# A change to a kernel

A Trainium2 kernel in Tile for eight cores. Each change is traced through the code before it is run; then its result is given, and at the end why.

## The inputs

From the reference program:

~~~python
kernel_name = 'mk_cond_resid_d2_seqx_r2_08221c'
~~~

The reference program's inputs, by name, type and shape, before any split over the cores:

~~~text
x: bfloat16 [4, 1024, 1024]
cond_2048: bfloat16 [4, 1024]
L0_cond_W_emb: bfloat16 [1024, 2048]
L0_cond_b_emb: bfloat16 [2048]
L0_cond_g_norm: bfloat16 [1024]
L0_cond_W_qkv: bfloat16 [1024, 3072]
L0_cond_g_q: bfloat16 [64]
L0_cond_g_k: bfloat16 [64]
L0_cond_W_out: bfloat16 [1024, 1024]
L1_cond_b: bfloat16 [1024]
~~~

## The kernel

This version passes the check below.

~~~python
import concourse.bass as bass
import concourse.tile as tile
from concourse import mybir
from concourse.libnrt import PhysicalAddress, get_dma_mask_from_physical, logical_to_physical_core_id
from concourse.masks import make_identity
BF = mybir.dt.bfloat16
F32 = mybir.dt.float32
A = mybir.AluOpType
AF = mybir.ActivationFunctionType
POOL = mybir.EngineType.Pool
SP = mybir.EngineType.SP
ALL = ("core_a", "core_b", "hbm")
PAIR = ("core_a", "core_b")
def input_shard_spec():
    return {
        "x": (PAIR, None, None),
        "L0_cond_W_emb": (None, ALL),
        "L0_cond_W_out": (None, "hbm"),
        "L1_cond_b": ("hbm",),
    }
def _target(arm, r):
    base = arm.logical - arm.logical % 8
    phys = logical_to_physical_core_id(base + r, arm.node_id_4)
    pa = PhysicalAddress.from_phys(phys, node_id=arm.node_id_4)
    return pa, get_dma_mask_from_physical(arm.pa.phys, phys)
def kernel(tc, ins, outs):
    nc = tc.nc
    x, cond = ins["x"], ins["cond_2048"]
    We, be = ins["L0_cond_W_emb"], ins["L0_cond_b_emb"]
    gn, Wqkv = ins["L0_cond_g_norm"], ins["L0_cond_W_qkv"]
    gq, gk = ins["L0_cond_g_q"], ins["L0_cond_g_k"]
    Wo, b1 = ins["L0_cond_W_out"], ins["L1_cond_b"]
    out = outs[0]
    pieces = [(0, 2), (256, 2), (512, 2), (768, 1), (896, 1)]
    gath0 = nc.dram_tensor("gath0", [128, 7, 2, 512], BF, kind="Internal")
    qb = [(0, 256), (256, 256), (512, 256), (768, 128), (896, 128)]
    sq_blk = [(0, 512), (512, 256), (768, 128), (896, 128)]
    trips = [(0, 0, 4), (1, 0, 4), (2, 0, 4), (3, 0, 4), (4, 0, 3), (4, 3, 4)]
    pid = nc.partition_id()
    half = pid & 1
    ENG = mybir.EngineType
    with (
        tc.sbuf_pool(name="sb", bufs=1) as sb,
        tc.sbuf_pool(name="wk", bufs=2) as wk,
        tc.sbuf_pool(name="pt", bufs=3) as pt,
        tc.psum_pool(name="psS", bufs=2) as psS,
        tc.psum_pool(name="psA", bufs=4) as psA,
        tc.manual_schedule(engines={ENG.PE, ENG.Activation, ENG.DVE, ENG.Pool, ENG.SP}),
    ):
        ident = sb.tile([128, 128], BF, name="ident")
        rows = [sb.tile([128, 128], BF, name=f"rows{i}") for i in range(2)]
        We_s = wk.tile([128, 8, 256], BF, name="We_s", tag="We", bufs=1)
        xt = [sb.tile([128, 1024], BF, name=f"xt{i}") for i in range(8)]
        Wall = wk.tile([128, 6, 8, 256], BF, name="Wall", tag="W", bufs=1)
        W_s = [[Wall[:, 2 * i + j] for j in range(2)] for i in range(2)]
        Wv = Wall[:, 4:6].rearrange("p a k c -> p (a k c)").rearrange("p (k c) -> p k c", k=8)
        Wo_s = [sb.tile([128, 4, 512], BF, name=f"Wo{i}") for i in range(2)]
        b1_s = sb.tile([128, 512], BF, name="b1_s")
        oT = [sb.tile([128, 4, n], BF, name=f"oT{i}") for i, (_, n) in enumerate(qb)]
        peer = [sb.tile([128, p1 - p0, qb[b][1]], BF, name=f"peer{i}") for i, (b, p0, p1) in enumerate(trips)]
        ssr = sb.tile([128, 8, 2], F32, name="ssr")
        ost = [None, None] + [sb.tile([128, n, 512], BF, name=f"ost{i + 2}") for i, (_, n) in enumerate(pieces[2:])]
        for t in rows:
            nc.vector.memset(t[:], 0.0)
        nc.scalar.dma_start(out=rows[0][0:32, :], in_=cond[:, :].rearrange("b (k c) -> (b k) c", c=128))
        nc.scalar.preload_act_table_set("natural_log_exp_and_others")
        nc.sync.dma_start(out=We_s[:], in_=We[:, :].rearrange("(k p) c -> p k c", p=128))
        nc.scalar.dma_start(out=rows[1][0:16, :], in_=be[:].rearrange("(r c) -> r c", c=128))
        nc.scalar.dma_start(out=rows[1][16:24, :], in_=gn[:].rearrange("(r c) -> r c", c=128))
        for w, g in enumerate((gq, gk)):
            nc.scalar.dma_start(
                out=rows[1][24 + w : 25 + w, :].rearrange("a (d c) -> a d c", d=2),
                in_=g[:].rearrange("(a d c) -> a d c", a=1, d=1).broadcast_to([1, 2, 64]),
            )
        xr = x[0, :, :].rearrange("(n p) d -> p n d", p=128)
        Wr = Wqkv[:, :].rearrange("(k p) c -> p k c", p=128)
        for i in range(4):
            nc.sync.dma_start(out=xt[i][:], in_=xr[:, i, :])
        for w in (1, 0):
            nc.sync.dma_start(out=W_s[w][0][:], in_=Wr[:, :, bass.ds(half * 512 + 1024 * w, 256)])
        for i in range(4, 8):
            nc.sync.dma_start(out=xt[i][:], in_=xr[:, i, :])
        nc.sync.dma_start(out=Wv[:], in_=Wr[:, :, bass.ds(half * 512 + 2048, 512)])
        for w in range(2):
            nc.sync.dma_start(out=W_s[w][1][:], in_=Wr[:, :, bass.ds(half * 512 + 1024 * w + 256, 256)])
        nc.sync.dma_start(
            out=Wo_s[0][:], in_=Wo[bass.ds(half * 512, 512), :].rearrange("(k p) c -> p k c", p=128)
        )
        nc.sync.dma_start(
            out=Wo_s[1][:], in_=Wo[bass.ds(512 - half * 512, 512), :].rearrange("(k p) c -> p k c", p=128)
        )
        nc.sync.dma_start(out=b1_s[:], in_=b1[:].rearrange("(a c) -> a c", a=1).broadcast_to([128, 512]))
        make_identity(nc, ident[:])
        e6 = sb.tile([128, 1], F32, name="e6")
        nc.vector.memset(e6[:], 1e-6)
        with tc.collective(
            replica_groups=[list(range(8))],
            shared_outs=[ssr[:]],
            sems=1,
        ) as cc:
            cps = psA.tile([128, 128], BF, name="cps", tag="acc")
            nc.tensor.transpose(cps[:], rows[0][:], ident[:])
            condT = sb.tile([128, 8, 4], BF, name="condT")
            nc.vector.tensor_copy(condT[:], cps[:, 0:32].rearrange("p (b k) -> p k b", b=4))
            eps = psA.tile([128, 2, 4], F32, name="eps", tag="acc")
            for c in range(2):
                for k in range(8):
                    nc.tensor.matmul(
                        eps[:, c, :],
                        We_s[:, k, 128 * c : 128 * c + 128],
                        condT[:, k, :],
                        start=(k == 0),
                        stop=(k == 7),
                    )
            ssm = sb.tile([128, 2, 4, 2], F32, name="ssm")
            nc.vector.tensor_copy(ssm[:], eps[:].unsqueeze(3).broadcast_to([128, 2, 4, 2]))
            inc = cc.remote_dma_broadcast_einops(
                ssr[:],
                ssm[:].rearrange("p c b d -> p c (b d)"),
                remote_sem=cc.sems[0],
                rearrange="R p c S -> S p R c",
            )
            cc.wait_inc(cc.sems[0], inc, acquire=[ssr[:]])
            vps = psA.tile([128, 128], BF, name="vps", tag="acc")
            nc.tensor.transpose(vps[:], rows[1][:], ident[:])
            vec = sb.tile([128, 26], F32, name="vec")
            ssx = sb.tile([128, 8], F32, name="ssx")
            rx = sb.tile([128, 8], F32, name="rx")
            xnT = wk.tile([128, 8, 1024], BF, name="xnT", tag="xnT", bufs=1)
            dg = {}
            KO = (4, 5, 6, 7, 0, 1, 2, 3)
            def x_stats(i):
                scr = wk.tile([128, 1024], BF, name="scr", tag=f"scr{i % 2}", bufs=1)
                if i % 2 == 0:
                    nc.scalar.activation(scr[:], xt[i][:], AF.Square, accum_out=ssx[:, i : i + 1])
                else:
                    nc.vector.scalar_tensor_tensor(
                        scr[:], xt[i][:], 1.0, xt[i][:], A.mult, A.mult, accum_out=ssx[:, i : i + 1]
                    )
            def x_rms(i, n=1):
                sl = slice(i, i + n)
                nc.scalar.activation(rx[:, sl], ssx[:, sl], AF.Ln, scale=1.0 / 1024, bias=e6[:])
                nc.scalar.activation(rx[:, sl], rx[:, sl], AF.Exp, scale=-0.5)
                for j in range(i, i + n):
                    dg[j] = wk.tile([128, 128], BF, name=f"dg{j}", tag="dg", bufs=4)
                    r1 = rx[:, j : j + 1]
                    if j == 1:
                        nc.scalar.activation(dg[j][:], ident[:], AF.Identity, scale=r1)
                    else:
                        nc.vector.tensor_scalar(dg[j][:], ident[:], r1, None, A.mult)
            def x_tr(ps, i, db):
                c = 128 * (i % 4)
                nc.tensor.matmul(
                    ps[:, c : c + 128], xt[i][:, 128 * db : 128 * db + 128], dg[i][:], start=True, stop=True
                )
            def x_mod(ps, th, db):
                dst = xnT[:, db, 512 * th : 512 * th + 512]
                if db in (0, 1, 4, 6):
                    nc.vector.tensor_scalar(
                        dst, ps, s1[:, db : db + 1], ssb[:, 8 + db : 9 + db], A.mult, A.add
                    )
                else:
                    nc.scalar.activation(
                        dst, ps, AF.Identity, scale=s1[:, db : db + 1], bias=ssb[:, 8 + db : 9 + db]
                    )
            def x_banks(n):
                big = [psS.tile([128, 2, 512], F32, name="psxx", tag="S") for _ in range(2)]
                return [big[i // 2][:, i % 2, :] for i in range(4)] + [
                    psA.tile([128, 512], F32, name="psx", tag="acc")[:] for _ in range(n)
                ]
            x_stats(0)
            x_stats(1)
            nc.vector.tensor_copy(vec[:], vps[:, 0:26])
            x_rms(0)
            x_stats(2)
            x_stats(3)
            for i in range(1, 4):
                x_rms(i)
            ssb = sb.tile([128, 16], F32, name="ssb")
            nc.vector.tensor_tensor(ssb[:], ssr[:].rearrange("p r c -> p (r c)"), vec[:, 0:16], A.add)
            s1 = sb.tile([128, 8], F32, name="s1")
            nc.vector.scalar_tensor_tensor(s1[:], ssb[:, 0:8], 1.0, vec[:, 16:24], A.add, A.mult)
            psx = x_banks(4)
            for i in range(4):
                for db in KO:
                    x_tr(psx[db], i, db)
            for db in KO:
                x_mod(psx[db], 0, db)
            msk = sb.tile([128, 4], BF, name="msk")
            gg = sb.tile([128, 1], F32, name="gg")
            g8 = sb.tile([128, 1], F32, name="g8")
            nc.gpsimd.tensor_tensor(gg[:], vec[:, 24:25], vec[:, 25:26], A.mult)
            nc.gpsimd.tensor_scalar(g8[:], gg[:], 0.125, None, A.mult)
            nc.gpsimd.tensor_tensor(gg[:], gg[:], gg[:], A.mult)
            nc.gpsimd.memset(msk[:], 0.0)
            for hh in range(2):
                sl = slice(64 * hh, 64 * hh + 64)
                nc.gpsimd.memset(msk[sl, hh : hh + 1], 1.0)
                nc.gpsimd.tensor_copy(msk[sl, 2 + hh : 3 + hh], gg[sl, :])
            V = sb.tile([128, 8, 8, 65], BF, name="V")
            nc.gpsimd.memset(V[:, :, :, 64:65], 1.0)
            xpT = sb.tile([128, 4, 1027], BF, name="xpT")
            nc.gpsimd.memset(xpT[:, :, 0:3], 0.0)
            dgc = sb.tile([128, 4, 4, 128], BF, name="dgc")
            wc = sb.tile([128, 4, 4], F32, name="wc")
            nc.gpsimd.tensor_copy(wc[:], condT[:, bass.ds((nc.gpsimd.partition_id() & 1) * 4, 4), :])
            nc.gpsimd.tensor_scalar(wc[:, :, 3:4], wc[:, :, 3:4], 1.0, None, A.add)
            def add_o(m):
                blk = Wo_s[0][:, m, 128 * m : 128 * m + 128]
                nc.gpsimd.tensor_tensor(blk, blk, ident[:], A.add)
            def taps(m):
                for j in range(4):
                    nc.gpsimd.tensor_scalar(dgc[:, m, j, :], ident[:], wc[:, m, j : j + 1], None, A.mult)
            qT = [sb.tile([128, 1024], BF, name=f"qT{p}") for p in range(4)]
            kT = [sb.tile([128, 1024], BF, name=f"kT{p}") for p in range(4)]
            rq = sb.tile([128, 2, 4, 4, 2], BF, name="rq")
            G = sb.tile([128, 2, 4, 4, 2], F32, name="G")
            raw, sq, rb = {}, {}, {}
            def U(p, w, th, late=False):
                ps = psA.tile([128, 512], F32, name="psq", tag="acc")
                for i, k in enumerate(KO):
                    nc.tensor.matmul(
                        ps[:],
                        W_s[w][p // 2][:, k, 128 * (p % 2) : 128 * (p % 2) + 128],
                        xnT[:, k, 512 * th : 512 * th + 512],
                        start=(i == 0),
                        stop=(i == 7),
                    )
                def evac():
                    sq[p, w, th] = wk.tile([128, 512], BF, name="sq", tag="sq", bufs=5)
                    raw[p, w, th] = wk.tile([128, 512], BF, name="raw", tag="raw", bufs=6)
                    nc.scalar.activation(sq[p, w, th][:], ps[:], AF.Square)
                    nc.vector.tensor_copy(raw[p, w, th][:], ps[:])
                if late:
                    return evac
                evac()
            def N1(p, w, th):
                n = 2 if w else 4
                ssq = psA.tile([128, 4, n], F32, name="ssq", tag="acc")
                for i in range(4):
                    nc.tensor.matmul(
                        ssq[:, i, :], sq[p, w, th][:, 128 * i : 128 * i + 128], msk[:, 0:n], start=True, stop=True
                    )
                ln = wk.tile([128, 4, 2], F32, name="ln", tag="ln")
                nc.scalar.activation(ln[:], ssq[:, :, 0:2], AF.Ln, scale=1.0 / 64, bias=e6[:])
                if w:
                    r = wk.tile([128, 4, 2], BF, name="r", tag="r")[:]
                else:
                    r = rq[:, th, p, :, :]
                nc.scalar.activation(r, ln[:], AF.Exp, scale=-0.5)
                if not w:
                    nc.vector.tensor_copy(G[:, th, p, :, :], ssq[:, :, 2:4])
                rb[p, w, th] = wk.tile([128, 4, 2, 64], BF, name="rb", tag="rb", bufs=4)
                nc.gpsimd.tensor_copy(rb[p, w, th][:], r.unsqueeze(3).broadcast_to([128, 4, 2, 64]))
            def N2(p, w, th):
                R = psA.tile([128, 512], F32, name="R", tag="acc")
                for i in range(4):
                    nc.tensor.matmul(
                        R[:, 128 * i : 128 * i + 128], rb[p, w, th][:, i, :, :], ident[:], start=True, stop=True
                    )
                sl = slice(512 * th, 512 * th + 512)
                if w:
                    nc.vector.tensor_tensor(kT[p][:, sl], raw[p, w, th][:], R[:], A.mult)
                else:
                    nc.vector.scalar_tensor_tensor(qT[p][:, sl], raw[p, w, th][:], g8[:], R[:], A.mult, A.mult)
            def VU(t):
                ps = psA.tile([128, 512], F32, name="psv", tag="acc")
                for k in range(8):
                    nc.tensor.matmul(
                        ps[:],
                        xnT[:, k, 128 * t : 128 * t + 128],
                        Wv[:, k, :],
                        start=(k == 0),
                        stop=(k == 7),
                    )
                nc.vector.tensor_copy(V[:, t, :, 0:64], ps[:].rearrange("p (h d) -> p h d", h=8))
            PT = {}
            def S(p, s, kts):
                q0, n = sq_blk[s]
                if (p, s) not in PT:
                    g = {512: 1, 256: 2, 128: 4}[n]
                    t = pt.tile([128, g, 8, 2, n], BF, name="PT", tag="PT")
                    for a in range(g):
                        PT[p + a, s] = t[:, a]
                g = 512 // n
                for k0 in kts[::g]:
                    ps = psS.tile([128, 2, g, n], F32, name="S", tag="S")
                    for j in range(g):
                        for hh in range(2):
                            sl = slice(64 * hh, 64 * hh + 64)
                            nc.tensor.matmul(
                                ps[:, hh, j, :],
                                kT[p][sl, 128 * (k0 + j) : 128 * (k0 + j) + 128],
                                qT[p][sl, q0 : q0 + n],
                                start=True,
                                stop=True,
                            )
                    nc.scalar.activation(
                        PT[p, s][:, k0 : k0 + g, :, :].rearrange("p j h q -> p h j q"), ps[:], AF.Exp
                    )
            def SH(p, b):
                S(p, 0, (2 * b, 2 * b + 1))
            def SQ(p, s, b):
                S(p, s, tuple(range(4 * b, 4 * b + 4)))
            o_t = {}
            def PV(p, b):
                q0, n = qb[b]
                s = max(i for i, (r, _) in enumerate(sq_blk) if r <= q0)
                c0, n = q0 - sq_blk[s][0], n // 128
                o = o_t[p, b] = wk.tile([128, 2, 128], BF, name="o", tag="o", bufs=4)
                ps = psA.tile([128, 2, 2, 65], F32, name="pso", tag="acc")
                for hh in range(2):
                    for a in range(n):
                        for kt in range(8):
                            nc.tensor.matmul(
                                ps[:, hh, a, :],
                                PT[p, s][:, kt, hh, c0 + 128 * a : c0 + 128 * a + 128],
                                V[:, kt, 2 * p + hh, :],
                                start=(kt == 0),
                                stop=(kt == 7),
                            )
                rc = wk.tile([128, 2, 2, 1], F32, name="rc", tag="rc")
                nc.vector.reciprocal(rc[:, :, 0:n, :], ps[:, :, 0:n, 64:65])
                nc.vector.tensor_tensor(
                    o[:, 0:n, :].rearrange("p a (h d) -> p h a d", h=2),
                    ps[:, :, 0:n, 0:64],
                    rc[:, :, 0:n, :].broadcast_to([128, 2, n, 64]),
                    A.mult,
                )
            def OT(p, b):
                n = qb[b][1]
                tp = psA.tile([128, 256], BF, name="tp", tag="acc")
                for a in range(n // 128):
                    nc.tensor.transpose(tp[:, 128 * a : 128 * a + 128], o_t[p, b][:, a, :], ident[:])
                nc.vector.tensor_copy(oT[b][:, p, :], tp[:, 0:n])
            def send_o(i):
                b, p0, p1 = trips[i]
                for arm in tc.SwitchCoreId([POOL], n=128):
                    pa, mask = _target(arm, (arm.logical % 8) ^ 1)
                    cc.remote_dma(
                        peer[i][:],
                        oT[b][:, p0:p1, :],
                        remote_sem=cc.sems[i],
                        pid=pa.pnc,
                        routing_id=pa.rid,
                        dma_engine_mask=mask,
                    )
                    cc.wait_inc(cc.sems[i], bin(mask).count("1"), acquire=[peer[i][:]])
            ops = {}
            pe_half = nc.tensor.partition_id() & 1
            def OPa(b, m, np=4):
                t0, n = qb[b]
                ps = ops[b, m] = psA.tile([128, 512], F32, name="psu", tag="acc")
                ms = slice(128 * m, 128 * m + 128)
                for p in range(np):
                    nc.tensor.matmul(ps[:, 0:n], Wo_s[0][:, p, ms], oT[b][:, p, :], start=(p == 0), stop=False)
                for i in range(n // 128):
                    nc.tensor.matmul(
                        ps[:, 128 * i : 128 * i + 128],
                        xt[t0 // 128 + i][:, bass.ds(pe_half * 512 + 128 * m, 128)],
                        ident[:],
                        start=False,
                        stop=False,
                    )
            def OPb(i, m):
                b, p0, p1 = trips[i]
                t0, n = qb[b]
                ps = ops[b, m]
                ms = slice(128 * m, 128 * m + 128)
                for p in range(p0, p1):
                    nc.tensor.matmul(ps[:, 0:n], Wo_s[1][:, p, ms], peer[i][:, p - p0, :], start=False, stop=(p == 3))
                if p1 == 4:
                    if n == 256 or m % 2:
                        nc.scalar.copy(xpT[:, m, 3 + t0 : 3 + t0 + n], ps[:, 0:n])
                    else:
                        nc.vector.tensor_copy(xpT[:, m, 3 + t0 : 3 + t0 + n], ps[:, 0:n])
            def OPc(b, m):
                n = qb[b][1]
                nc.tensor.matmul(
                    ops[b, m][:, 0:n], Wo_s[0][:, 3, 128 * m : 128 * m + 128], oT[b][:, 3, :], start=False, stop=False
                )
            def OP(b, m):
                OPa(b, m)
                OPb(b, m)
            def CV(t):
                for pc, (r0, n) in enumerate(pieces):
                    if r0 <= 128 * t < r0 + 128 * n:
                        break
                i = t - r0 // 128
                ps = psA.tile([128, 512], F32, name="psc", tag="acc")
                t0 = 128 * t
                for m in range(4):
                    for j in range(4):
                        nc.tensor.matmul(
                            ps[:, 128 * m : 128 * m + 128],
                            xpT[:, m, t0 + j : t0 + j + 128],
                            dgc[:, m, j, :],
                            start=(j == 0),
                            stop=(j == 3),
                        )
                nc.vector.tensor_tensor(ost[pc][:, i, :], ps[:], b1_s[:], A.add)
            cva = {}
            ost01 = wk.tile([128, 2, 2, 512], BF, name="ost01", tag="We", bufs=1)
            ost[0:2] = ost01[:, 0], ost01[:, 1]
            pend = []
            def CVA(pc, m):
                t0 = pieces[pc][0]
                if m == 0:
                    cva[pc] = wk.tile([128, 4, 256], BF, name="cvy", tag=f"scr{pc % 2}", bufs=1)
                acc = wk.tile([128, 256], F32, name="cvacc", tag="cvacc", bufs=3)
                nc.scalar.activation(acc[:], xpT[:, m, t0 : t0 + 256], AF.Identity, scale=wc[:, m, 0:1])
                pend.append((pc, m, acc))
            def CVD():
                while pend:
                    pc, m, acc = pend.pop(0)
                    t0 = pieces[pc][0]
                    for j in range(1, 4):
                        dst = cva[pc][:, m, :] if j == 3 else acc[:]
                        nc.vector.scalar_tensor_tensor(
                            dst, xpT[:, m, t0 + j : t0 + j + 256], wc[:, m, j : j + 1], acc[:], A.mult, A.add
                        )
            def CVT(pc):
                for i in range(2):
                    ps = psA.tile([128, 512], BF, name="psc", tag="acc")
                    for m in range(4):
                        nc.tensor.transpose(
                            ps[:, 128 * m : 128 * m + 128], cva[pc][:, m, 128 * i : 128 * i + 128], ident[:]
                        )
                    nc.vector.tensor_tensor(ost[pc][:, i, :], ps[:], b1_s[:], A.add)
            def OV(b, m):
                OP(b, m)
                CVD()
                CVA(b, m)
            def send_out(pc):
                r0, n = pieces[pc]
                orows = out[:, r0 : r0 + 128 * n, :].rearrange("b (i p) (h c) -> b h p i c", p=128, h=2)
                sem = cc.sems[6 + pc]
                for arm in tc.SwitchCoreId([POOL, SP], n=128):
                    r = arm.logical % 8
                    if r:
                        pa, mask = _target(arm, 0)
                        cc.remote_dma(
                            gath[pc][:, r - 1, :, :],
                            ost[pc][:],
                            remote_sem=sem,
                            pid=pa.pnc,
                            routing_id=pa.rid,
                            dma_engine_mask=mask,
                        )
                    else:
                        tot = sum(
                            bin(get_dma_mask_from_physical(_target(arm, k)[0].phys, arm.pa.phys)).count("1")
                            for k in range(1, 8)
                        )
                        nc.sync.dma_start(out=orows[0, 0], in_=ost[pc][:])
                        cc.wait_inc(sem, tot, acquire=[gath[pc]])
                        nc.sync.dma_start(out=orows[0, 1], in_=gath[pc][:, 0, :, :])
                        if n == 1:
                            nc.sync.dma_start(
                                out=out[1:4, r0 : r0 + 128, :].rearrange("b p (h c) -> p b h c", h=2),
                                in_=gath[pc][:, 1:7, 0, :].rearrange("p (b h) c -> p b h c", h=2),
                            )
                        else:
                            for k in range(2, 8):
                                nc.sync.dma_start(out=orows[k // 2, k % 2], in_=gath[pc][:, k - 1, :, :])
            e1 = U(0, 1, 0, True)
            e2 = U(0, 0, 0, True)
            e3 = U(1, 1, 0, True)
            for i in range(4, 8):
                x_stats(i)
            x_rms(4, 4)
            e1()
            psx = x_banks(0)
            for db in range(4):
                for i in range(4, 8):
                    x_tr(psx[db], i, db)
            e2()
            e3()
            N1(0, 1, 0)
            N1(0, 0, 0)
            for db in range(4):
                x_mod(psx[db], 1, db)
            def x_late(db):
                ps = psA.tile([128, 512], F32, name="psx", tag="acc")
                for i in range(4, 8):
                    x_tr(ps, i, db)
                x_mod(ps[:], 1, db)
            U(1, 0, 0)
            x_late(4); x_late(5)
            N2(0, 1, 0)
            VU(0)
            N2(0, 0, 0)
            x_late(6); x_late(7)
            VU(1)
            SH(0, 0); U(0, 1, 1); N1(1, 1, 0); N1(1, 0, 0)
            SH(0, 1); U(1, 1, 1); N1(0, 1, 1); N2(1, 1, 0); VU(2); N2(0, 1, 1); N2(1, 0, 0)
            SH(0, 2); VU(3); N1(1, 1, 1)
            SH(0, 3); VU(4); N2(1, 1, 1)
            SH(1, 0); VU(5); U(2, 1, 0)
            SH(1, 1); VU(6); N1(2, 1, 0)
            SH(1, 2); U(2, 0, 0); N2(2, 1, 0)
            SH(1, 3); VU(7); N1(2, 0, 0); U(2, 1, 1); N2(2, 0, 0)
            SH(2, 0); PV(0, 0); N1(2, 1, 1); U(3, 1, 0); N2(2, 1, 1)
            SH(2, 1); PV(0, 1); U(3, 0, 0); N1(3, 1, 0)
            SH(2, 2); U(3, 1, 1); N2(3, 1, 0); N1(3, 0, 0); OT(0, 0)
            SH(2, 3); PV(1, 0); N1(3, 1, 1); N2(3, 0, 0); OT(0, 1); U(0, 0, 1)
            SH(3, 0); PV(1, 1); N1(0, 0, 1); N2(3, 1, 1); OT(1, 0); U(1, 0, 1)
            for m in range(4):
                add_o(m)
            SH(3, 1); N2(0, 0, 1); U(2, 0, 1); N1(1, 0, 1); OT(1, 1)
            SH(3, 2); PV(2, 0); N1(2, 0, 1); N2(1, 0, 1); U(3, 0, 1); N2(2, 0, 1)
            SH(3, 3); PV(2, 1); N1(3, 0, 1); OT(2, 0)
        g1 = wk.tile([128, 8, 2, 512], BF, name="g1", tag="xnT", bufs=1)
        gw = wk.tile([128, 24, 512], BF, name="gw", tag="W", bufs=1)
        g4 = sb.tile([128, 7, 1, 512], BF, name="g4")
        gath = [
            gath0[:, :, :, :],
            g1[:, 0:7],
            gw[:, 0:14].rearrange("p (k n) c -> p k n c", n=2),
            gw[:, 14:21].rearrange("p (k n) c -> p k n c", n=1),
            g4[:],
        ]
        with tc.collective(
            replica_groups=[list(range(8))], shared_outs=[*[t[:] for t in peer], *gath], sems=11
        ) as cc:
            SQ(0, 1, 0); PV(3, 0); OT(2, 1); N2(3, 0, 1)
            SQ(0, 1, 1); PV(3, 1); OT(3, 0)
            send_o(0)
            SQ(1, 1, 0); PV(0, 2); OT(3, 1)
            send_o(1)
            SQ(1, 1, 1); OV(0, 0); OT(0, 2); OV(0, 1)
            taps(0)
            SQ(2, 1, 0); PV(1, 2); OV(0, 2); OT(1, 2)
            taps(1)
            SQ(2, 1, 1); OV(0, 3); OV(1, 0)
            taps(2)
            SQ(3, 1, 0); PV(2, 2); OV(1, 1); OT(2, 2)
            taps(3)
            SQ(3, 1, 1); OV(1, 2); CVT(0)
            send_out(0)
            SQ(0, 2, 0); SQ(0, 2, 1); PV(3, 2); OV(1, 3); OT(3, 2)
            send_o(2)
            SQ(1, 2, 0); SQ(1, 2, 1); PV(0, 3); PV(1, 3); CVD(); OT(0, 3); CVT(1); OT(1, 3)
            send_out(1)
            SQ(2, 2, 0); SQ(2, 2, 1); OV(2, 0); OV(2, 1); PV(2, 3)
            SQ(3, 2, 0); SQ(3, 2, 1); OV(2, 2); OT(2, 3)
            SQ(0, 3, 0); SQ(0, 3, 1); PV(3, 3); OV(2, 3); OT(3, 3)
            send_o(3)
            CVD()
            SQ(1, 3, 0); SQ(1, 3, 1); PV(0, 4); CVT(2); OT(0, 4)
            send_out(2)
            SQ(2, 3, 0); SQ(2, 3, 1); PV(1, 4); OP(3, 0); OP(3, 1); OT(1, 4)
            SQ(3, 3, 0); SQ(3, 3, 1); PV(2, 4); OP(3, 2); OP(3, 3); OT(2, 4)
            send_o(4)
            CV(6)
            send_out(3)
            PV(3, 4)
            OPa(4, 0, 3)
            OPa(4, 1, 3)
            OT(3, 4)
            send_o(5)
            for m in range(2, 4):
                OPa(4, m, 3)
            for m in range(4):
                OPc(4, m)
                OPb(4, m)
            for m in range(4):
                OPb(5, m)
            CV(7)
            send_out(4)
~~~

## The check

Each version is built for the chip and then run in the instruction-level simulator with its race detector on. The run must end, and the outputs must be finite and agree with the reference within bounds. A version can fail by a data race, a semaphore race, a deadlock, NaN or inf, wrong values, a read of memory that it has not written, or a refusal by the build. The simulator fills memory that was never written with NaN and refuses most reads of bytes that still belong to an earlier tile. Tile gives a tile its slot at its first write; tiles of one tag take their slots in the order in which the code first writes them, while other ready work may be reordered; a deadlock over slots is found when the kernel is built.

## Change 1, to the kernel above

~~~diff
--- before.py
+++ after.py
@@ -18,6 +18,7 @@
         "L0_cond_W_out": (None, "hbm"),
         "L1_cond_b": ("hbm",),
     }
+LIMIT = 72.0
 def _target(arm, r):
     base = arm.logical - arm.logical % 8
     phys = logical_to_physical_core_id(base + r, arm.node_id_4)
@@ -333,6 +334,72 @@
                 for a in range(n // 128):
                     nc.tensor.transpose(tp[:, 128 * a : 128 * a + 128], o_t[p, b][:, a, :], ident[:])
                 nc.vector.tensor_copy(oT[b][:, p, :], tp[:, 0:n])
+            ones = sb.tile([128, 1], BF, name="ones")
+            nc.gpsimd.memset(ones[:], 1.0)
+            nsafe = sb.tile([1, 2], mybir.dt.int32, name="nsafe")
+            safe = {}
+            def bound(th):
+                b2 = wk.tile([128, 32], F32, name="b2", tag="b2", bufs=1)
+                ok = wk.tile([128, 32], BF, name="ok", tag="ok", bufs=1)
+                r2 = rq[:, th].rearrange("p a i h -> p (a i h)")
+                nc.vector.tensor_tensor(b2[:], r2, r2, A.mult)
+                nc.vector.tensor_tensor(b2[:], b2[:], G[:, th].rearrange("p a i h -> p (a i h)"), A.mult)
+                nc.vector.tensor_scalar(ok[:], b2[:], LIMIT * LIMIT, None, A.is_le)
+                ps = psA.tile([1, 32], F32, name="nok", tag="acc")
+                nc.tensor.matmul(ps[:], ones[:], ok[:], start=True, stop=True)
+                nf = wk.tile([1, 1], F32, name="nf", tag="nf", bufs=1)
+                nc.vector.reduce_sum(nf[:], ps[:], axis=mybir.AxisListType.X)
+                nc.vector.tensor_copy(nsafe[:, th : th + 1], nf[:])
+                safe[th] = nc.values_load(
+                    nsafe[0:1, th : th + 1],
+                    engines=[ENG.PE, ENG.Activation, ENG.DVE],
+                    skip_runtime_bounds_check_because="a count, only compared",
+                )
+            def slow(th, items):
+                with tc.If(safe[th] < 4096):
+                    for p, b in items:
+                        q0, n = qb[b]
+                        for a in range(n // 128):
+                            osl = wk.tile([128, 4, 2, 64], BF, name="osl", tag="rb", bufs=4)
+                            for hh in range(2):
+                                sl = slice(64 * hh, 64 * hh + 64)
+                                ps = psS.tile([128, 2, 512], F32, name="S", tag="S")
+                                for j in range(2):
+                                    nc.tensor.matmul(
+                                        ps[:, j, :],
+                                        qT[p][sl, q0 + 128 * a : q0 + 128 * a + 128],
+                                        kT[p][sl, 512 * j : 512 * j + 512],
+                                        start=True,
+                                        stop=True,
+                                    )
+                                mx = wk.tile([128, 1], F32, name="mx", tag="mx", bufs=1)
+                                nc.vector.reduce_max(mx[:], ps[:].rearrange("p j k -> p (j k)"), axis=mybir.AxisListType.X)
+                                nc.vector.tensor_scalar(mx[:], mx[:], -1.0, None, A.mult)
+                                op = psA.tile([128, 2, 2, 65], F32, name="pso", tag="acc")
+                                for j in range(2):
+                                    e = wk.tile([128, 512], BF, name="e", tag="raw", bufs=6)
+                                    nc.scalar.activation(e[:], ps[:, j, :], AF.Exp, bias=mx[:])
+                                    tp = psA.tile([128, 512], BF, name="tp", tag="acc")
+                                    for i in range(4):
+                                        cs = slice(128 * i, 128 * i + 128)
+                                        nc.tensor.transpose(tp[:, cs], e[:, cs], ident[:])
+                                    et = wk.tile([128, 512], BF, name="et", tag="sq", bufs=5)
+                                    nc.vector.tensor_copy(et[:], tp[:])
+                                    for i in range(4):
+                                        kt = 4 * j + i
+                                        nc.tensor.matmul(
+                                            op[:, 0, 0, :],
+                                            et[:, 128 * i : 128 * i + 128],
+                                            V[:, kt, 2 * p + hh, :],
+                                            start=(kt == 0),
+                                            stop=(kt == 7),
+                                        )
+                                rc = wk.tile([128, 2, 2, 1], F32, name="rc", tag="rc")
+                                nc.vector.reciprocal(rc[:, 0, 0, :], op[:, 0, 0, 64:65])
+                                nc.vector.tensor_scalar(osl[:, 0, hh, :], op[:, 0, 0, 0:64], rc[:, 0, 0, :], None, A.mult)
+                            tp = psA.tile([128, 256], BF, name="tp", tag="acc")
+                            nc.tensor.transpose(tp[:, 0:128], osl[:, 0, :, :].rearrange("p h d -> p (h d)"), ident[:])
+                            nc.vector.tensor_copy(oT[b][:, p, 128 * a : 128 * a + 128], tp[:, 0:128])
             def send_o(i):
                 b, p0, p1 = trips[i]
                 for arm in tc.SwitchCoreId([POOL], n=128):
@@ -504,6 +571,7 @@
             SH(2, 1); PV(0, 1); U(3, 0, 0); N1(3, 1, 0)
             SH(2, 2); U(3, 1, 1); N2(3, 1, 0); N1(3, 0, 0); OT(0, 0)
             SH(2, 3); PV(1, 0); N1(3, 1, 1); N2(3, 0, 0); OT(0, 1); U(0, 0, 1)
+            bound(0)
             SH(3, 0); PV(1, 1); N1(0, 0, 1); N2(3, 1, 1); OT(1, 0); U(1, 0, 1)
             for m in range(4):
                 add_o(m)
@@ -523,11 +591,13 @@
         with tc.collective(
             replica_groups=[list(range(8))], shared_outs=[*[t[:] for t in peer], *gath], sems=11
         ) as cc:
-            SQ(0, 1, 0); PV(3, 0); OT(2, 1); N2(3, 0, 1)
-            SQ(0, 1, 1); PV(3, 1); OT(3, 0)
+            SQ(0, 1, 0); PV(3, 0); PV(3, 1); OT(2, 1); N2(3, 0, 1)
+            SQ(0, 1, 1); OT(3, 0); OT(3, 1)
+            slow(0, [(p, b) for b in (0, 1) for p in range(4)])
             send_o(0)
-            SQ(1, 1, 0); PV(0, 2); OT(3, 1)
             send_o(1)
+            SQ(1, 1, 0); PV(0, 2)
+            bound(1)
             SQ(1, 1, 1); OV(0, 0); OT(0, 2); OV(0, 1)
             taps(0)
             SQ(2, 1, 0); PV(1, 2); OV(0, 2); OT(1, 2)
@@ -539,18 +609,21 @@
             SQ(3, 1, 1); OV(1, 2); CVT(0)
             send_out(0)
             SQ(0, 2, 0); SQ(0, 2, 1); PV(3, 2); OV(1, 3); OT(3, 2)
+            slow(1, [(p, 2) for p in range(4)])
             send_o(2)
             SQ(1, 2, 0); SQ(1, 2, 1); PV(0, 3); PV(1, 3); CVD(); OT(0, 3); CVT(1); OT(1, 3)
             send_out(1)
             SQ(2, 2, 0); SQ(2, 2, 1); OV(2, 0); OV(2, 1); PV(2, 3)
             SQ(3, 2, 0); SQ(3, 2, 1); OV(2, 2); OT(2, 3)
             SQ(0, 3, 0); SQ(0, 3, 1); PV(3, 3); OV(2, 3); OT(3, 3)
+            slow(1, [(p, 3) for p in range(4)])
             send_o(3)
             CVD()
             SQ(1, 3, 0); SQ(1, 3, 1); PV(0, 4); CVT(2); OT(0, 4)
             send_out(2)
             SQ(2, 3, 0); SQ(2, 3, 1); PV(1, 4); OP(3, 0); OP(3, 1); OT(1, 4)
             SQ(3, 3, 0); SQ(3, 3, 1); PV(2, 4); OP(3, 2); OP(3, 3); OT(2, 4)
+            slow(1, [(p, 4) for p in range(3)])
             send_o(4)
             CV(6)
             send_out(3)
@@ -558,6 +631,7 @@
             OPa(4, 0, 3)
             OPa(4, 1, 3)
             OT(3, 4)
+            slow(1, [(3, 4)])
             send_o(5)
             for m in range(2, 4):
                 OPa(4, m, 3)
~~~

### Trace

1. The diff, hunk by hunk.
 - `LIMIT = 72.0`: a host constant.
 - Definitions: `ones` [128,1] BF (Pool memset), `nsafe` [1,2] int32; `bound(th)` with tags b2, ok, nf (bufs=1) and one "acc" bank; `slow(th, items)` under `tc.If`, using tags rb, S, mx, raw, sq, acc, rc and writing `oT`.
 - `bound(0)` goes before `SH(3, 0)` in the first collective.
 - Second collective, start: `PV(3, 1)` and `OT(3, 1)` move up, `slow(0, ...)` stands before `send_o(0)`, `send_o(1)` moves up, and `bound(1)` follows `PV(0, 2)`.
 - `slow(1, ...)` stands before `send_o(2)`, `(3)`, `(4)` and `(5)`.

2. Space. The bytes per partition, in 32-byte units, are as follows.
 - ident 256, rows 512, We 4096, xt 16384, W 24576, Wo 8192, b1 1024, oT 8192, peer 8192: 71424.
 - ssr 64, ost 4096, e6 32, condT 64, ssm 64, vec 128, ssx and rx 64, ssb and s1 96: 76032.
 - xnT 16384, scr 4096, dg 1024, msk/gg/g8 96, V 8320, xpT 8224, dgc 4096, wc 64: 118336.
 - qT and kT 16384, rq 128, G 256, sq 5120, raw 6144, ln and r 128, rb 4096: 150592.
 - PT 49152, o 2048, rc 64, cvacc 3072, g4 7168: 212096.
 - The SBUF page of the Trainium skill gives about 208 KiB usable, so roughly 700 were free. New: ones 32, nsafe 32, b2 128, ok 64, nf 32, mx 32, together 320. The total is 212416, leaving roughly 400. The slow-path tiles reuse tags at no larger a size: osl 1024 in rb, e and et 1024 in raw and sq. It fits, narrowly.

3. What `bound` reads. `rq[:, th]` and `G[:, th]` need all four p. For th=0 the writers are `N1(0, 0, 0)`, `N1(1, 0, 0)`, `N1(2, 0, 0)` and `N1(3, 0, 0)`, the last in the `SH(2, 2)` row, two rows before `bound(0)`. For th=1 they are `N1(0, 0, 1)` to `N1(3, 0, 1)`, the last in the `SH(3, 3)` row, in the first collective. G takes `ssq[:, :, 2:4]`, present because n is 4 when w is 0. `ones` is set on Pool before the main body. All is written.

4. Operands of `bound`. r2 is [128,32] BF and b2 F32, both SBUF at partition 0. The matmul has K=128, M=1, N=32 into one bank. `reduce_sum` reads one PSUM tensor, row 0 only, into F32. The largest sum is 128 x 32 = 4096, exact in fp32 and in the int32 copy. `safe < 4096` is therefore true exactly when some bound exceeds LIMIT. The bound itself: |q·g| is sqrt(r²G), a normalised k has length about 8 and g8 carries 1/8, so a score is at most about sqrt(b2). At 72 exp stays finite in fp32 and bf16.

5. Can `values_load` hang? PE, ACT and DVE read `nsafe`, which DVE writes after PE's count matmul, which needs DVE's `ok`. ACT feeds it through earlier `N1` work. PE's load stands after its own matmul, and DVE's load after its copy, so no engine waits on something behind its own load. No cycle.

6. Which engines does the If need? The body uses `nc.tensor`, `nc.scalar` and `nc.vector` only, exactly the three engines given to `values_load`. Pool's `send_o` reads `oT` after the block. If the block is skipped, Pool still has to see `OT`'s writes and the block's exit. Tile makes all semaphores and treats an If as one unit, so that join is its work; the lines for it are not printed. Subset control flow over Pool already stands in `send_o`.

7. Slots of "acc" (4 banks) in `slow`. Live at once are `op` and one `tp`. At `slow(0)`, and after `OV(1, 3)`, `OV(2, 3)` and `OP(3, 3)`, no ops bank is open, because `OPb` with p1 = 4 has copied each out. The tight place is `slow(1, [(3, 4)])`: `OPa(4, 0, 3)` and `OPa(4, 1, 3)` hold two banks open until `OPc`/`OPb`. The inner order is tp(j=0), op, tp(j=1). Two held plus op plus tp is four. tp(j=1) takes the bank freed by `tensor_copy(et[:], tp[:])`, and hh=1's op the one freed by hh=0's final `tensor_scalar`. Does a fixed rotation break this? The passing code writes ops0, ops1, tp, ops2, ops3, where rotation would send ops3 to ops0's bank, still held; so slots come from the free ones. Exactly enough.

8. Other slots. psS: each [128,2,512] F32 is two banks; two buffers, and a slow `ps` is released after the second `Exp`. rb: osl follows `N1(3, 0, 1)`'s tile, which is read by `N2(3, 0, 1)`, written ahead of `slow(0)`. raw and sq: `U(3, 0, 1)` is the last other user, consumed by the same `N2` and `N1`. mx has one buffer: hh=1 waits for hh=0's two `Exp`s, which wait only on PE and DVE work already queued.

9. The `o` and PT moves. At `PV(3, 1)` the unread o tiles are (2,1), (3,0) and (3,1): three of four. PT (3,0) is read by `PV(3, 0)` and `PV(3, 1)`, now earlier, before the (0,2) tile needs its slot. `OT(3, 1)` is written after `PV(3, 1)`. Ordered.

10. Does each send see final oT? `slow(0)` covers b=0 and 1, all p, after `OT(3, 0)` and `OT(3, 1)`. b=2 follows `OT(3, 2)`; b=3 follows `OT(3, 3)`; trip 4 sends p 0..2 after `OT(2, 4)`; trip 5 sends p=3 after `OT(3, 4)`. `OPa(4, m, 3)` reads p 0..2, which the last slow does not touch. `OPa(0, ...)` comes after `slow(0)`.

11. Semaphores: `send_o(1)` still uses `cc.sems[1]` once with its own wait. Sends 0 and 1 keep their order on Pool, alike on both partners, and each core sends before waiting. A core taking the slow path merely delays its peer.

12. Slow arithmetic, if taken. Scores [128 q, 1024 k] lie in two banks; max over both, `bias=mx` negated; e is transposed per 128 keys, so `et` is [k, q], contracted with `V[:, kt, 2p+hh, :]` over kt 0..7; column 64 holds the sum. osl[:, 0] is [q, 2·64], transposed into oT columns 128a. One PSUM input per VectorE op; the scalars are in SBUF as [128,1] F32. This matches `PV`/`OT`.

13. Open accumulation beside slow matmuls: `OPa(4, 0)` and `OPa(4, 1)` leave groups open, and a start flag clears a whole bank by the PSUM page of the Trainium skill. Live tiles never share a bank here, so these survive.

14. Weighing. No certain fault was found. The riskiest new access is the acc demand of the last `slow`, closed by `nc.vector.tensor_copy(et[:], tp[:])`, which frees the fourth bank. What remains is the builder's handling of the If and the roughly 400 bytes of slack. The forecast is that it passes.

Verdict before the run: it passes the check (chance of passing: 72 in 100).

### Result

The version deadlocked.

~~~text
concourse.bass_interp.DeadlockException: Deadlock detected!
Tile tp_7000 (needed by I-6989, BassTileConditionalBlock from kernel.py::359) is waiting for a slot of tag 'acc' of pool 'psA' (bufs=4); only 2 of that tag's slots are held (by psu_6976, psu_6981), but this control-flow block can't start until as many are free as its body uses.
If the tiles on a line above must be live at the same time, raise bufs= for their tag or give some of them another tag.
Core 0, ins I-7066, BassTileSwitchBlock from kernel.py::405 deadlocked waiting for instruction I-7065, InstTensorCopy from kernel.py::402 to complete in instruction I-7066
Core 0, ins I-7324, InstMatmult from kernel.py::423 deadlocked waiting for instruction I-6989, BassTileConditionalBlock from kernel.py::359 to start in instruction I-7324
Core 0, ins I-7324, InstMatmult from kernel.py::423 deadlocked waiting for instruction I-7064, InstMatmult from kernel.py::401 to start in instruction I-7324
Core 0, ins I-7325, InstMatmult from kernel.py::423 deadlocked waiting for instruction I-7324, InstMatmult from kernel.py::423 to start in instruction I-7325
Core 0, ins I-7325, InstMatmult from kernel.py::423 deadlocked waiting for instruction I-7064, InstMatmult from kernel.py::401 to start in instruction I-7325
Core 0, ins I-7326, InstMatmult from kernel.py::423 deadlocked waiting for instruction I-7325, InstMatmult from kernel.py::423 to start in instruction I-7326
Core 0, ins I-7327, InstMatmult from kernel.py::425 deadlocked waiting for instruction I-7064, InstMatmult from kernel.py::401 to start in instruction I-7327
Core 0, ins I-7327, InstMatmult from kernel.py::425 deadlocked waiting for instruction I-7326, InstMatmult from kernel.py::423 to start in instruction I-7327
Core 0, ins I-7329, InstMatmult from kernel.py::423 deadlocked waiting for instruction I-7324, InstMa
~~~

## Trying a fix

Block I-6989 (line 359, `with tc.If(safe[th] < 4096):`) never starts. It wants a slot for `tp_7000`, tag 'acc', while psu_6976 and psu_6981 hold two of four: the banks of `OPa(4, 0, 3)` and `OPa(4, 1, 3)`. They stay live until `OPb(5, m)`, which reads what `send_o(5)` exchanges, and I-7066 of that send waits for I-7065 in the block. Step 7 counted two held plus `op` and one `tp`, reusing banks inside the body. The message instead requires the body's slots free before the block starts. The body writes seven 'acc' tiles, so it likely takes all four. The added `slow(1, [(3, 4)])` sets this off. No open `psu` spans the other `slow` calls. Both `OPa` calls must follow the block; `OT(3, 4)` must precede it. The message is cut.

~~~diff
--- before.py
+++ after.py
@@ -629,10 +629,8 @@
             send_out(3)
             PV(3, 4)
-            OPa(4, 0, 3)
-            OPa(4, 1, 3)
             OT(3, 4)
             slow(1, [(3, 4)])
             send_o(5)
-            for m in range(2, 4):
+            for m in range(4):
                 OPa(4, m, 3)
             for m in range(4):
~~~

At the last block every earlier 'acc' tile has its final reader ahead of it, so all four slots can become free. The four `OPa(4, m, 3)` then take four slots, as before, and `OPb(5, m)` frees them ahead of `CV(7)`. They read p 0 to 2 of `oT[4]`, final by then. SBUF use is unchanged. The remaining risk is a fault in the If or the loaded counts that the build failure hid; passing is the likelier outcome. Chance of passing: 82 in 100.

The patched version passed the check.

The run confirms that the block starts once no `psu` tile is open; it was not run on a chip. The patch cures the fault, giving up two `OPa` calls ahead of `OT(3, 4)` and `send_o(5)`. That the body takes all four slots is a guess at left-out lines: the runs show only more than two. So "Both `OPa` calls must follow" is unproven; one left ahead was not tried. No other `slow` needs mending.

## Why change 1 failed

The rule comes from the message; the count is not printed, but it exceeds two. An open tile whose last reader depends on the block then closes a cycle, if it leaves too few slots of its tag free for the block to start. Before the change no If stood between `OPa(4, 1, 3)` and `OPc`; the straight-line `OT(3, 4)` needed one "acc" slot beside the two held.

On a chip. The build stops while the instructions are being ordered, so no program exists and nothing reaches a chip.

The trace in hindsight. Step 7 found the place and closed it wrongly: "Two held plus op plus tp is four." It counted tiles live at one moment inside the block, as if the block needed no more than that to start. Step 6 had already said that Tile treats "an If as one unit", but the slot count was not redone with that in mind.

Step 7's argument that slots come from the free ones does not bear on entry to the block. Step 14 repeated the error by naming `nc.vector.tensor_copy(et[:], tp[:])` as the closing line; that release runs inside the block, so it frees nothing before the block starts. Step 5 looked for a cycle only around the register load; its finding there stands. The patched version leaves the body alone and changes what is open at its entry, and it passes.

To carry over. When a Tile If is inserted while tiles of a tag used in its body are open outside, check that enough slots of that tag can be free before the block starts, counting as held each open tile whose last reader depends on the block; do not take the number of tiles live at one moment inside the body for what entry demands. Here two free slots were not enough, while the patched version starts the same body, which writes seven tiles of the tag, with the tag's four slots, so the demand is not the number of tiles written either.
